# Attention stage: shorter lag between the score pass and the shifted-score, softmax and weighting pipeline

A Trainium2 kernel in raw Bass, reviewed for correctness before it was run.

## The reference

~~~python
import numpy as np
import jax
import jax.numpy as jnp
def _softmax(x, axis=-1):
    return jax.nn.softmax(x, axis=axis)
def _gelu(x):
    return jax.nn.gelu(x, approximate=True)
def _silu(x):
    return jax.nn.silu(x)
def _sigmoid(x):
    return jax.nn.sigmoid(x)
def _layernorm(x, axis=-1, eps=1e-05):
    m = jnp.mean(x, axis=axis, keepdims=True)
    v = jnp.var(x, axis=axis, keepdims=True)
    return (x - m) / jnp.sqrt(v + eps)
def _scatter_add(tgt, idx, src, axis=0):
    return tgt.at[idx].add(src)
def _segment_sum(src, seg, n):
    return jax.ops.segment_sum(src, seg, n)
kernel_name = 'mk_macaron_d2_jaxref_r8_de271d'
def setup_inputs(seed: int=0):
    np.random.seed(seed)
    _w = jnp.asarray
    def _L0_attn_setup():
        import math
        import jax, jax.numpy as jnp
        import numpy as np
        B, S, D, H = (2, 256, 256, 16)
        HD = D // H
        ROPE_BASE = 10000.0
        def _rope_cos_sin(seqlen, dim):
            inv_freq = 1.0 / ROPE_BASE ** (jnp.arange(0, dim, 2, dtype=jnp.float32) / dim)
            t = jnp.arange(seqlen, dtype=jnp.float32)
            freqs = jnp.outer(t, inv_freq)
            return (jnp.cos(freqs), jnp.sin(freqs))
        key = jax.random.key(seed)
        k0, k1, k2 = jax.random.split(key, 3)
        return {'x': jax.random.normal(k0, (B, S, D), dtype=jnp.float32), 'Wqkv': jax.random.normal(k1, (D, 3 * D), dtype=jnp.float32) * 0.02, 'bqkv': jnp.zeros((3 * D,), dtype=jnp.float32), 'Wout': jax.random.normal(k2, (D, D), dtype=jnp.float32) * 0.02, 'bout': jnp.zeros((D,), dtype=jnp.float32)}
    _L0_attn_in = _L0_attn_setup()
    def _L0_ffn_setup():
        import jax, jax.numpy as jnp
        import numpy as np
        NUM_EXPERTS = 8
        TOP_K = 2
        key = jax.random.key(seed)
        ks = jax.random.split(key, 7)
        B, S, H, I, E = (4, 256, 256, 256, NUM_EXPERTS)
        sc = 0.02
        return {'hidden_states': jax.random.normal(ks[0], (B, S, H), dtype=jnp.float32), 'gate_w': jax.random.normal(ks[1], (E, H), dtype=jnp.float32) * sc, 'gate_b': jax.random.normal(ks[2], (E,), dtype=jnp.float32) * sc, 'w1': jax.random.normal(ks[3], (E, 2 * I, H), dtype=jnp.float32) * sc, 'b1': jax.random.normal(ks[4], (E, 2 * I), dtype=jnp.float32) * sc, 'w2': jax.random.normal(ks[5], (E, H, I), dtype=jnp.float32) * sc, 'b2': jax.random.normal(ks[6], (E, H), dtype=jnp.float32) * sc}
    _L0_ffn_in = _L0_ffn_setup()
    def _L1_attn_setup():
        import math
        import jax, jax.numpy as jnp
        import numpy as np
        HID = 256
        H = 16
        HKV = 8
        D = HID // H
        F = D
        SEQ = 256
        BATCH = 2
        THETA = 10000.0
        def _rotate_half(x):
            x1, x2 = (x[..., :x.shape[-1] // 2], x[..., x.shape[-1] // 2:])
            return jnp.concatenate((-x2, x1), axis=-1)
        def _softmax_kernel(x, R):
            n = jnp.sqrt(jnp.sum(x * x, axis=-1, keepdims=True))
            x = x / jnp.maximum(n, 1e-06)
            p = jnp.einsum('...d,ed->...e', x, R)
            feats = jnp.concatenate([jnp.sin(p), jnp.cos(p)], axis=-1)
            return feats / math.sqrt(F)
        key = jax.random.key(seed)
        ks = jax.random.split(key, 10)
        s = lambda k, shape, scale=0.02: jax.random.normal(k, shape, dtype=jnp.float32) * scale
        return {'hidden_states': jax.random.normal(ks[0], (BATCH, SEQ, HID), dtype=jnp.float32), 'Wq': s(ks[1], (HID, HID)), 'bq': s(ks[2], (HID,)), 'Wk': s(ks[3], (HKV * D, HID)), 'bk': s(ks[4], (HKV * D,)), 'Wv': s(ks[5], (HKV * D, HID)), 'bv': s(ks[6], (HKV * D,)), 'Wo': s(ks[7], (HID, HID)), 'bo': s(ks[8], (HID,)), 'rand_matrix': jax.random.normal(ks[9], (F // 2, D), dtype=jnp.float32)}
    _L1_attn_in = _L1_attn_setup()
    def _L1_ffn_setup():
        import jax, jax.numpy as jnp
        import numpy as np
        B, S, D, H = (4, 256, 256, 1024)
        def fwht(x):
            orig_shape = x.shape
            n = orig_shape[-1]
            x = x.reshape(-1, n)
            h = 1
            while h < n:
                xb = x.reshape(-1, n // (2 * h), 2, h)
                a = xb[:, :, 0, :]
                b = xb[:, :, 1, :]
                x = jnp.stack([a + b, a - b], axis=2).reshape(-1, n)
                h *= 2
            scale = jnp.asarray(1.0 / np.sqrt(n), dtype=x.dtype)
            return (x * scale).reshape(orig_shape)
        key = jax.random.key(seed)
        kx, k1, k2, k3 = jax.random.split(key, 4)
        x = jax.random.normal(kx, (B, S, D), dtype=jnp.float32)
        W1 = jax.random.normal(k1, (H, D), dtype=jnp.float32) * (1.0 / np.sqrt(D))
        W2 = jax.random.normal(k2, (D, H), dtype=jnp.float32) * (1.0 / np.sqrt(H))
        W3 = jax.random.normal(k3, (H, D), dtype=jnp.float32) * (1.0 / np.sqrt(D))
        return {'x': x, 'W1': W1, 'W2': W2, 'W3': W3}
    _L1_ffn_in = _L1_ffn_setup()
    _d = {'L0_attn_x': _L0_attn_in['x'], 'L0_attn_Wqkv': _L0_attn_in['Wqkv'], 'L0_attn_bqkv': _L0_attn_in['bqkv'], 'L0_attn_Wout': _L0_attn_in['Wout'], 'L0_attn_bout': _L0_attn_in['bout'], 'L0_ffn_gate_w': _L0_ffn_in['gate_w'], 'L0_ffn_gate_b': _L0_ffn_in['gate_b'], 'L0_ffn_w1': _L0_ffn_in['w1'], 'L0_ffn_b1': _L0_ffn_in['b1'], 'L0_ffn_w2': _L0_ffn_in['w2'], 'L0_ffn_b2': _L0_ffn_in['b2'], 'L1_attn_Wq': _L1_attn_in['Wq'], 'L1_attn_bq': _L1_attn_in['bq'], 'L1_attn_Wk': _L1_attn_in['Wk'], 'L1_attn_bk': _L1_attn_in['bk'], 'L1_attn_Wv': _L1_attn_in['Wv'], 'L1_attn_bv': _L1_attn_in['bv'], 'L1_attn_Wo': _L1_attn_in['Wo'], 'L1_attn_bo': _L1_attn_in['bo'], 'L1_attn_rand_matrix': _L1_attn_in['rand_matrix'], 'L1_ffn_W1': _L1_ffn_in['W1'], 'L1_ffn_W2': _L1_ffn_in['W2'], 'L1_ffn_W3': _L1_ffn_in['W3']}
    _x0 = _d['L0_attn_x']
    _d['L0_attn_x'] = jax.random.normal(jax.random.fold_in(jax.random.key(seed), 1), (4, 512, 256), dtype=_x0.dtype)
    del _x0
    return _d
def reference(L0_attn_x, L0_attn_Wqkv, L0_attn_bqkv, L0_attn_Wout, L0_attn_bout, L0_ffn_gate_w, L0_ffn_gate_b, L0_ffn_w1, L0_ffn_b1, L0_ffn_w2, L0_ffn_b2, L1_attn_Wq, L1_attn_bq, L1_attn_Wk, L1_attn_bk, L1_attn_Wv, L1_attn_bv, L1_attn_Wo, L1_attn_bo, L1_attn_rand_matrix, L1_ffn_W1, L1_ffn_W2, L1_ffn_W3):
    def _L0_attn_ref(x, Wqkv, bqkv, Wout, bout):
        import math
        import jax, jax.numpy as jnp
        import numpy as np
        B, S, D, H = (2, 256, 256, 16)
        HD = D // H
        ROPE_BASE = 10000.0
        def _rope_cos_sin(seqlen, dim):
            inv_freq = 1.0 / ROPE_BASE ** (jnp.arange(0, dim, 2, dtype=jnp.float32) / dim)
            t = jnp.arange(seqlen, dtype=jnp.float32)
            freqs = jnp.outer(t, inv_freq)
            return (jnp.cos(freqs), jnp.sin(freqs))
        b, s, d = x.shape
        hd = d // H
        qkv = (x @ Wqkv + bqkv).reshape(b, s, 3, H, hd)
        q, k, v = (qkv[:, :, 0], qkv[:, :, 1], qkv[:, :, 2])
        cos, sin = _rope_cos_sin(s, hd)
        c = cos[:, None, :]
        si = sin[:, None, :]
        def rot(t):
            t1, t2 = jnp.split(t.astype(jnp.float32), 2, axis=-1)
            return jnp.concatenate([t1 * c - t2 * si, t1 * si + t2 * c], axis=-1).astype(x.dtype)
        q = rot(q)
        k = rot(k)
        scale = 1.0 / math.sqrt(hd)
        scores = jnp.einsum('bthd,bshd->bhts', q, k * scale)
        causal_mask = jnp.triu(jnp.full((s, s), -10000.0, dtype=scores.dtype), 1)
        attn = jax.nn.softmax(scores + causal_mask, axis=-1)
        ctx = jnp.einsum('bhts,bshd->bthd', attn, v).reshape(b, s, d)
        return ctx @ Wout + bout
    def _L0_ffn_ref(hidden_states, gate_w, gate_b, w1, b1, w2, b2):
        import jax, jax.numpy as jnp
        import numpy as np
        NUM_EXPERTS = 8
        TOP_K = 2
        B, S, H = hidden_states.shape
        x = hidden_states.reshape(-1, H)
        logits = x @ gate_w.T + gate_b
        top_vals, top_idx = jax.lax.top_k(logits, TOP_K)
        routing = jax.nn.softmax(top_vals.astype(jnp.float32), axis=-1).astype(x.dtype)
        out = jnp.zeros_like(x)
        E = w1.shape[0]
        for e in range(E):
            h = x @ w1[e].T + b1[e]
            x_glu = h[:, 0::2]
            x_lin = h[:, 1::2]
            y = x_glu * jax.nn.sigmoid(1.702 * x_glu) * (x_lin + 1.0)
            ye = y @ w2[e].T + b2[e]
            we = jnp.sum(routing * (top_idx == e), axis=-1)
            out = out + ye * we[:, None]
        return out.reshape(B, S, H)
    def _L1_attn_ref(hidden_states, Wq, bq, Wk, bk, Wv, bv, Wo, bo, rand_matrix):
        import math
        import jax, jax.numpy as jnp
        import numpy as np
        HID = 256
        H = 16
        HKV = 8
        D = HID // H
        F = D
        SEQ = 256
        BATCH = 2
        THETA = 10000.0
        def _rotate_half(x):
            x1, x2 = (x[..., :x.shape[-1] // 2], x[..., x.shape[-1] // 2:])
            return jnp.concatenate((-x2, x1), axis=-1)
        def _softmax_kernel(x, R):
            n = jnp.sqrt(jnp.sum(x * x, axis=-1, keepdims=True))
            x = x / jnp.maximum(n, 1e-06)
            p = jnp.einsum('...d,ed->...e', x, R)
            feats = jnp.concatenate([jnp.sin(p), jnp.cos(p)], axis=-1)
            return feats / math.sqrt(F)
        b, s, _ = hidden_states.shape
        q = (hidden_states @ Wq.T + bq).reshape(b, s, H, D).transpose(0, 2, 1, 3)
        k = (hidden_states @ Wk.T + bk).reshape(b, s, HKV, D).transpose(0, 2, 1, 3)
        v = (hidden_states @ Wv.T + bv).reshape(b, s, HKV, D).transpose(0, 2, 1, 3)
        inv_freq = 1.0 / THETA ** (jnp.arange(0, D, 2, dtype=jnp.float32) / D)
        freqs = jnp.arange(s, dtype=jnp.float32)[:, None] * inv_freq[None, :]
        emb = jnp.concatenate((freqs, freqs), axis=-1)
        cos = jnp.cos(emb)[None, None, :, :]
        sin = jnp.sin(emb)[None, None, :, :]
        q = q * cos + _rotate_half(q) * sin
        k = k * cos + _rotate_half(k) * sin
        rep = H // HKV
        k = jnp.repeat(k, rep, axis=1)
        v = jnp.repeat(v, rep, axis=1)
        qp = _softmax_kernel(q, rand_matrix)
        kp = _softmax_kernel(k, rand_matrix)
        kv = jnp.einsum('bhsf,bhsd->bsfd', kp, v)
        out = jnp.einsum('bhsf,bsfd->bhsd', qp, kv)
        out = out.reshape(b, s, HID)
        return out @ Wo.T + bo
    def _L1_ffn_ref(x, W1, W2, W3):
        import jax, jax.numpy as jnp
        import numpy as np
        B, S, D, H = (4, 256, 256, 1024)
        def fwht(x):
            orig_shape = x.shape
            n = orig_shape[-1]
            x = x.reshape(-1, n)
            h = 1
            while h < n:
                xb = x.reshape(-1, n // (2 * h), 2, h)
                a = xb[:, :, 0, :]
                b = xb[:, :, 1, :]
                x = jnp.stack([a + b, a - b], axis=2).reshape(-1, n)
                h *= 2
            scale = jnp.asarray(1.0 / np.sqrt(n), dtype=x.dtype)
            return (x * scale).reshape(orig_shape)
        up_gate = jnp.einsum('bsd,hd->bsh', x, W1)
        up_lin = jnp.einsum('bsd,hd->bsh', x, W3)
        hidden = jax.nn.silu(up_gate) * up_lin
        hidden = fwht(hidden)
        out = jnp.einsum('bsh,dh->bsd', hidden, W2)
        return out
    x = L0_attn_x
    x = x + 0.5 * _L0_ffn_ref(_layernorm(x, axis=-1), L0_ffn_gate_w, L0_ffn_gate_b, L0_ffn_w1, L0_ffn_b1, L0_ffn_w2, L0_ffn_b2)
    x = x + _L0_attn_ref(_layernorm(x, axis=-1), L0_attn_Wqkv, L0_attn_bqkv, L0_attn_Wout, L0_attn_bout)
    x = x + 0.5 * _L0_ffn_ref(_layernorm(x, axis=-1), L0_ffn_gate_w, L0_ffn_gate_b, L0_ffn_w1, L0_ffn_b1, L0_ffn_w2, L0_ffn_b2)
    x = x + 0.5 * _L1_ffn_ref(_layernorm(x, axis=-1), L1_ffn_W1, L1_ffn_W2, L1_ffn_W3)
    x = x + _L1_attn_ref(_layernorm(x, axis=-1), L1_attn_Wq, L1_attn_bq, L1_attn_Wk, L1_attn_bk, L1_attn_Wv, L1_attn_bv, L1_attn_Wo, L1_attn_bo, L1_attn_rand_matrix)
    x = x + 0.5 * _L1_ffn_ref(_layernorm(x, axis=-1), L1_ffn_W1, L1_ffn_W2, L1_ffn_W3)
    return x
_drawn_inputs = setup_inputs
def setup_inputs(seed=0):
    import zlib
    import numpy as np
    out = dict(_drawn_inputs(seed))
    spreads = {'L0_attn_bqkv': (0.0, 0.1), 'L0_attn_bout': (0.0, 0.1)}
    factors = {'L0_attn_Wqkv': 4.117,
     'L0_ffn_gate_b': 7.598,
     'L0_ffn_b1': 8.0,
     'L0_ffn_b2': 3.501,
     'L1_attn_bq': 8.0,
     'L1_attn_bk': 8.0,
     'L1_attn_bv': 8.0,
     'L1_attn_bo': 3.24}
    for name, (base, spread) in spreads.items():
        noise = np.random.default_rng([zlib.crc32(name.encode()), seed]).standard_normal(out[name].shape)
        drawn = base * np.exp(spread * noise) if base else spread * noise
        out[name] = jnp.asarray(drawn.astype(out[name].dtype))
    for name, factor in factors.items():
        out[name] = (out[name] * factor).astype(out[name].dtype)
    return out
~~~

## The kernel before

This version passed the check below.

Parts that the change does not touch are left out, as marked.

~~~python
from contextlib import ExitStack
import numpy as np
import concourse.bass as bass
from concourse import mybir
ALU = mybir.AluOpType
ACT = mybir.ActivationFunctionType
F32 = mybir.dt.float32
F32R = mybir.dt.float32r
U32 = mybir.dt.uint32
I32 = mybir.dt.int32
AX_X = mybir.AxisListType.X
P = 128
BATCH, SEQ, D = 4, 512, 256
TOKENS = BATCH * SEQ
TILES = TOKENS // P
BATCH_P = P // BATCH
BT = SEQ // P
KC = D // P
EPS = 1e-5
E, I = 8, 256
IC = I // P
HID = 1024
HC = HID // P
H, HD = 16, 16
HALF = HD // 2
HKV = 8
MASK = -10000.0
SK = 64
NB = 2 * -(-((2 * TOKENS + E * (P - 1)) // P) // 2)
PAIRS = NB // 2
REAL = 2 * TOKENS
LO_ROW = 32
ROUND_P = 1.5 * 2.0 ** 23 * P
REC_W1 = KC * 2 * I
REC_W2 = IC * D
REC = REC_W1 + REC_W2 + 2 * IC
# ... lines 37 to 40 left out
class Semaphores:
# ... lines 42 to 44 left out
    def __call__(self, name):
        self.held.append(self.nc.alloc_semaphore(name=f"{self.tag}_{name}"))
# ... lines 47 to 179 left out
def program(nc, ins, out):
    with ExitStack() as ctx:
        sb = lambda n, shape, dt=F32: ctx.enter_context(nc.sbuf_tensor(n, shape, dt))
        sem = lambda n: ctx.enter_context(nc.semaphore(n))
        g = Shared()
        g.ps = ctx.enter_context(nc.psum_tensor("ps", [P, 8, 512], F32))
        g.x = sb("x", [P, TILES, D])
        g.turned_dram = [nc.dram_tensor(f"x_turned{n}", (TOKENS, D), F32, kind="Internal").ap() for n in range(2)]
# ... lines 188 to 213 left out
        g.low_dram = nc.dram_tensor("low_weights", (E // 2, P, REC_W1 + REC_W2), F32, kind="Internal").ap()
        g.route_dram = nc.dram_tensor("route_rows", (2 * TILES, P), F32, kind="Internal").ap()
        g.xn_dram = nc.dram_tensor("xn_rows", (TOKENS, D), F32, kind="Internal").ap()
        g.made_dram = nc.dram_tensor("made_rows", (REAL + NB * P, D), F32, kind="Internal").ap()
# ... lines 218 to 221 left out
        upper = lambda c, n, shape: [c.enter_context(nc.sbuf_tensor(f"{n}{q}", shape, F32R, side="right"))
# ... lines 223 to 242 left out
        ctx.enter_context(nc.sbuf_tensor("w_space", [P, one], F32, side="right"))
# ... lines 244 to 276 left out
class Region:
    def __init__(self, nc, ctx, name, size):
# ... lines 279 to 281 left out
        ctx.enter_context(nc.sbuf_tensor(name, [P, size // 4], F32))
# ... lines 283 to 319 left out
def experts_stage(nc, g, ins, which, x_dram, f):
    with ExitStack() as ctx:
        tag = f"moe{which}"
        sb = lambda n, shape, dt=F32: ctx.enter_context(nc.sbuf_tensor(f"{tag}_{n}", shape, dt))
# ... lines 324 to 343 left out
        AHEAD = 3
# ... lines 345 to 385 left out
        LOADED = E // 2 if which == 1 else 0
# ... lines 387 to 420 left out
        Y_BANK, O_BANK = g.ps[:, 6, :], g.ps[:, 7, :]
# ... lines 422 to 939 left out
                if j + 1 < PAIRS:
                    low_x(j + 1)
                if j < PAIRS:
                    gate(j)
                    product(j)
                if 1 <= j <= PAIRS:
                    low_y(j - 1)
                if 0 <= j - 2 < len(jobs):
                    low_later(j - 2)
            if which == 0:
                dve.wait_ge(route_done, 2)
                nc.vector.tensor_scalar(route[:, :, :], route[:, :, :], 0.5, None, ALU.mult)
            if which == 1:
                dve.wait_ge(w3_hi, 1)
                nc.vector.tensor_tensor(g.w3[1][:, :, :], w3_raw[:, :, :], f32(g.w3[0][:, :, :]), ALU.subtract)
                for b in range(BATCH):
                    dve.wait_ge(x_here[b], 16)
                dve.wait_ge(route_here, 16)
                add_rows(nc, g, f, dve, 0, 0)
                add_rows(nc, g, f, dve, 0, 1)
                dve.wait_ge(f.combined, 2)
                f.first_norm.stats(dve, 0, x_block(0))
                add_rows(nc, g, f, dve, 1, 0)
                f.first_norm.normalise(dve, 0, x_block(0))
                add_rows(nc, g, f, dve, 1, 1)
                f.first_norm.low(dve, 0, 0, f.xt[0][:, 0, :, :], f.xt[1][:, 0, :, :])
                dve.wait_ge(w2_hi, 1)
def attention_stage(nc, g, ins):
    with ExitStack() as ctx:
        sb = lambda n, shape, dt=F32: ctx.enter_context(nc.sbuf_tensor(f"att_{n}", shape, dt))
        sem = Semaphores(nc, ctx, "att")
        early = Region(nc, ctx, "att_early", 2 * 3 * D * 4 + BATCH * 2 * BT * D * 4)
        b_src = early("b_src", [P, 3 * D])
        b_hi = early("b_hi", [P, 3 * D], F32R)
        early.again()
        probs = early("probs", [P, 3, 2, 1280])
        summed = early("summed", [P, BT, SEQ])
        turns = Region(nc, ctx, "att_turns", 8192)
        xn = turns("xn", [P, BT, D])
        rot = turns("rot", [P, 2, 2 * D])
        turns.again()
        g.xn = turns("after_xn", [P, 2, BT, D])
        xt = [sb(f"xt{q}", [P, KC, SEQ], F32R) for q in range(2)]
        ct = [sb(f"ct{q}", [P, KC, SEQ], F32R) for q in range(2)]
        b_row = sb("b_row", [P, 3 * D], F32R)
        bout = sb("bout", [P, D])
        b_v = sb("b_v", [P, KC])
        rope_c = sb("rope_c", [P, BT, HD])
        rope_s = sb("rope_s", [P, BT, HD])
        mask = sb("mask", [P, SEQ])
        qk = sb("qk", [P, 2, 2 * D])
        part_b = sb("part_b", [P, 2, 2 * D])
        v = sb("v", [P, 2, BT, H, HD + 1])
        q_stack = sb("q_stack", [P, 2, BT, H, SK], F32R)
        k_stack = sb("k_stack", [P, 2, BT, H, SK], F32R)
        qt = sb("qt", [P, 4, SEQ], F32R)
        kt = sb("kt", [P, 4, SEQ], F32R)
        inv_sum = sb("inv_sum", [P, BT, H])
        context = sb("context", [P, BT, D])
        consts, zeroed, ready, cleared = sem("consts"), sem("zeroed"), sem("ready"), sem("cleared")
        b_hi_done, b_row_done = sem("b_hi_done"), sem("b_row_done")
        bv_hi_done, bv_lo_done, bv_ps, bout_done = sem("bv_hi_done"), sem("bv_lo_done"), sem("bv_ps"), sem("bout_done")
        combined = sem("combined")
        xn_done, xt_ps, xhi_done, xlo_done = sem("xn_done"), sem("xt_ps"), sem("xhi_done"), sem("xlo_done")
        qk_ps, qk_out, v_ps, v_out = sem("qk_ps"), sem("qk_out"), sem("v_ps"), sem("v_out")
        a_done, b_done, rot_done, hi_done, lo_done = (
            sem("a_done"), sem("b_done"), sem("rot_done"), sem("hi_done"), sem("lo_done"))
        q_ps, q_out, k_ps, k_out = sem("q_ps"), sem("q_out"), sem("k_ps"), sem("k_out")
        shift_here = [sem(f"shift_here{q}") for q in range(2)]
        s_ps, max_done, st_ps, exp_done, causal = sem("s_ps"), sem("max_done"), sem("st_ps"), sem("exp_done"), sem("causal")
        pv_done, sum_out, sum_turned, inv_done, context_done = (
            sem("pv_done"), sem("sum_out"), sem("sum_turned"), sem("inv_done"), sem("context_done"))
        ct_ps, chi_done, clo_done, out_ps, x_biased, x_added = (
            sem("ct_ps"), sem("chi_done"), sem("clo_done"), sem("out_ps"), sem("x_biased"), sem("x_added"))
        x_stored = sem("x_stored")
        xn_stored = [sem(f"xn_stored{b}") for b in range(BATCH)]
        norm = Norm(nc, sem, g, "norm", BATCH)
        after = Norm(nc, sem, g, "after", 2)
        choice = Choice(nc, sem, g, after, lambda q, b: xt[q][:, :, :], qk[0:2 * E, :, :], 2)
        STEPS = 3
        WIDTH = (H // 2) * STEPS
        ALL = BATCH * WIDTH
        LAG = 7
        SCORES = ((0, 1), (2,), (3,))
        SHIFTED = ((0,), (1,), (2, 3))
        PAIR = H // 2
        CARRY = 2
        part = lambda j: sum((BT - a) * P for a in range(j))
        LAST = BATCH - 1
        AFTER = ((5, LAST * WIDTH + 1), (5, LAST * WIDTH + 7), (5, None), (2, None))
        bank_of = lambda m: AFTER[m][0]
        PIECES_OF = {2 * WIDTH + 3: (0, (0, 1)), 2 * WIDTH + 4: (0, (2,)), 2 * WIDTH + 6: (0, (3,)),
                     2 * WIDTH + 10: (0, (BT,)), 2 * WIDTH + 21: (0, (BT + 2,)), 2 * WIDTH + 22: (0, (BT + 3,)),
                     3 * WIDTH + 1: (1, (0, 1)), 3 * WIDTH + 2: (1, (2, 3)), 3 * WIDTH + 3: (1, (BT,)),
                     3 * WIDTH + 5: (1, (BT + 2,)), 3 * WIDTH + 6: (1, (BT + 3,)),
                     ALL + 1: (2, range(BT + 1)), ALL + 3: (2, (BT + 2, BT + 3))}
        RSTD_AT = {2 * WIDTH + 11: 0, 3 * WIDTH + 4: 1, ALL + 2: 2}
        GROUP_TURNS = {ALL + 2: (0, 4), ALL + 4: (1, 4), ALL + 7: (2, 1)}
        def at_step(t, offset):
            return [m for m, (_, begin) in enumerate(AFTER) if begin is not None and t == begin + offset]
        block = ctx.enter_context(nc.Block())
        @block.sync
        def _(sp):
            row = lambda ap: ap.rearrange("(a n) -> a n", a=1)
            sp.dma_start(rope_c[:, :, :], ins["rope_c"]).then_inc(consts, 16)
            sp.dma_start(rope_s[:, :, :], ins["rope_s"]).then_inc(consts, 16)
            sp.dma_start(mask[:, :], ins["mask"]).then_inc(consts, 16)
            sp.dma_start(bout[:, :], row(ins["bout"]).partition_broadcast(P)).then_inc(consts, 16)
            for k in range(KC):
                sp.dma_start(b_v[:, k:k + 1], ins["bqkv"][2 * D + k * P:2 * D + (k + 1) * P]
                             .rearrange("(p a) -> p a", a=1)).then_inc(consts, 16)
            sp.wait_ge(zeroed, 1)
            for r in (0, LO_ROW):
                sp.dma_start(b_src[r:r + 1, :], row(ins["bqkv"])).then_inc(consts, 16)
            load_back(sp, g, 1)
            for b in range(2, BATCH):
                sp.wait_ge(g.back_here[b - 2], 32)
                load_back(sp, g, b)
            def place_shift(w):
                sp.wait_ge(q_out, w + CARRY + 1)
                for a in range(2):
                    at = 64 * a + 3 * HD
                    sp.dma_start(f32(qt[at:at + 1, w % 4, :]), f32(qt[at + 1:at + 2, (w + CARRY) % 4, :])) \
                        .then_inc(shift_here[w % 2], 16)
            def store_x(b):
                sp.wait_ge(x_added, 2 * b + 2)
                sp.dma_start(by_tiles(g.turned_dram[0], b), g.x[:, b * BT:(b + 1) * BT, :]).then_inc(x_stored, 16)
            def store_xn(b):
                sp.wait_ge(after.xn_done, b + 1)
                sp.dma_start(by_tiles(g.xn_dram[:, :], b), g.xn[:, b % 2, :, :]).then_inc(xn_stored[b], 16)
            for w in range(BATCH * PAIR):
                place_shift(w)
            for b in range(2, BATCH):
                store_x(b)
                store_xn(b)
            sp.wait_ge(x_stored, 16 * BATCH)
            for b in range(BATCH):
                sp.wait_ge(xn_stored[b], 16)
        CONSTS = 16 * 8
        @block.gpsimd
        def _(pool):
            nc.gpsimd.memset(b_src[:, :], 0.0).then_inc(zeroed, 1)
            for q in range(2):
                nc.gpsimd.memset(f32(k_stack[:, q, :, :, 3 * HD:SK]), 1.0)
                nc.gpsimd.memset(f32(q_stack[:, q, :, :, 3 * HD:SK]), 0.0)
                last = nc.gpsimd.memset(v[:, q, :, :, HD:HD + 1], 1.0)
            last.then_inc(ready, 1)
            norm.rstd(pool, 0)
            pool.wait_ge(consts, CONSTS)
            def biased(b):
                pool.wait_ge(xn_done, b + 1)
                pool.wait_ge(bout_done, 1)
                rows = g.x[:, b * BT:(b + 1) * BT, :]
                nc.gpsimd.tensor_tensor(rows, rows, bout[:, :].unsqueeze(1).to_broadcast([P, BT, D]), ALU.add) \
                    .then_inc(x_biased, 1)
            def swapped(n):
                pool.wait_ge(qk_out, n + 1)
                if n >= 2:
                    pool.wait_ge(rot_done, n - 1)
                src = qk[:, n % 2, :].rearrange("p (h s e) -> p h s e", s=2, e=HALF)
                dst = part_b[:, n % 2, :].rearrange("p (h s e) -> p h s e", s=2, e=HALF)
                for s in range(2):
                    last = nc.gpsimd.tensor_tensor(
                        dst[:, :, s, :], src[:, :, 1 - s, :],
                        rope_s[:, n % BT, s * HALF:(s + 1) * HALF].unsqueeze(1).to_broadcast([P, 2 * H, HALF]),
# ... lines 1105 to 1125 left out
            norm.rstd(pool, 1)
            for t in range(ALL + LAG + 1):
                b, u = t // WIDTH, t % WIDTH
                front = b + 1
                if LAG < t:
                    keep_causal(t - LAG - 1)
                if front < BATCH:
                    if u == 7:
# ... lines 1134 to 1156 left out
        def _(pe):
# ... lines 1158 to 1163 left out
            PIECES = 7
            STEPS_K = [(k, a, c) for k in range(KC) for a, c in ((0, 0), (0, 1), (1, 0))]
# ... lines 1166 to 1222 left out
            def shifted(t):
# ... lines 1224 to 1226 left out
                for a in range(2):
# ... lines 1228 to 1235 left out
                    last.then_inc(st_ps, 1)
            def weigh(group, j):
                b = group // 4
                if j == BT - 1:
# ... lines 1240 to 1245 left out
                    h = 4 * (group % 4) + c
                    last = nc.tensor.matmul(g.ps[32 * c:32 * c + HD + 1, 7, j * P:SEQ], v[:, b % 2, j, h, :],
                                            probs[:, w % 3, a, part(j):part(j) + SEQ - j * P],
                                            start=(j == BT - 1), stop=(j == 0), skip_group_check=True)
                if j == 0:
                    last.then_inc(pv_done, 1)
            def turn_sums(b, i, bank):
                if i == 0:
                    pe.wait_ge(sum_out, 4 * b + 4)
                for q in range(4):
                    last = nc.tensor.transpose(g.ps[:, bank, q * P:(q + 1) * P], summed[:, q, i * P:(i + 1) * P],
                                               g.ident[:, :])
                last.then_inc(sum_turned, 1)
            def turn_group(q, bank):
                pe.wait_ge(sum_out, 4 * LAST + q + 1)
                for i in range(BT):
                    last = nc.tensor.transpose(g.ps[:, bank, i * P:(i + 1) * P], summed[:, q, i * P:(i + 1) * P],
                                               g.ident[:, :])
                last.then_inc(sum_turned, 1)
            def turn_context(b, k, bank):
                pe.wait_ge(context_done, 4 * b + (2 * k + 2 if b == LAST else 4))
                for i in range(BT):
                    last = nc.tensor.transpose(g.ps[:, bank, i * P:(i + 1) * P], context[:, i, k * P:(k + 1) * P],
                                               g.ident[:, :])
                last.then_inc(ct_ps, 1)
            def project_half(b, half, bank):
                pe.wait_ge(clo_done, 2 * b + 2)
                steps = [(k, a, c) for k in range(KC) for a, c in ((0, 0), (0, 1), (1, 0))]
                for i in range(2):
                    t = 2 * half + i
                    for q, (k, a, c) in enumerate(steps):
                        last = nc.tensor.matmul(g.ps[:, bank, i * D:(i + 1) * D], ct[a][:, k, t * P:(t + 1) * P],
                                                g.wout[c][:, k, :], start=(q == 0), stop=(q == len(steps) - 1))
                last.then_inc(out_ps, 1)
            def project_last(k, half, bank):
                pe.wait_ge(clo_done, 2 * LAST + k + 1)
                for i in range(2):
                    t = 2 * half + i
                    for a, c in ((0, 0), (0, 1), (1, 0)):
                        last = nc.tensor.matmul(g.ps[:, bank, i * D:(i + 1) * D], ct[a][:, k, t * P:(t + 1) * P],
                                                g.wout[c][:, k, :], start=(k == 0 and i == 0 and a == 0 and c == 0),
                                                stop=(k == KC - 1 and i == 1 and a == 1), skip_group_check=True)
                if k == KC - 1:
                    last.then_inc(out_ps, 1)
            def turn_after(m):
                if m == 0:
                    pe.wait_ge(x_added, 2 * (BATCH - 2))
                elif m == 1:
                    pe.wait_ge(choice.gates_out, 1)
                    pe.wait_ge(choice.logits_added, 1)
                else:
                    pe.wait_ge(x_added, 2 * (m + 1))
                after.turn(pe, m, bank_of(m))
            pe.wait_ge(g.back_here[0], 32)
            spin(nc, g, 0, 26)
            turn_x(0, 0, 0)
            turn_x(0, 1, 1)
            pe.wait_ge(b_row_done, 1)
            for i in range(BT):
                if i >= 2:
                    pe.wait_ge(qk_out, i - 1)
                    pe.wait_ge(v_out, i - 1)
                project_qk(0, i, 2 + i % 2)
                project_v(0, i, 5 + i % 2)
            project_b_v()
            for i in (2, 3):
                pe.wait_ge(lo_done, i)
                spin(nc, g, 0, 10)
            turn_q(0)
            turn_k(0)
            for t in range(ALL + LAG + 5):
                b, u = t // WIDTH, t % WIDTH
                s, step = t // STEPS, t % STEPS
                if t == 0:
                    pe.wait_ge(xlo_done, 2)
                    pe.wait_ge(bout_done, 1)
                if t == LAG:
                    pe.wait_ge(qk_out, 4)
                if t < ALL:
                    scores(t)
                if LAG <= t < ALL + LAG:
                    shifted(t - LAG)
                if 14 <= t and (t - 14) // 6 < 4 * BATCH:
                    if (t - 14) % 6 == 0:
                        weigh((t - 14) // 6, 3)
                        weigh((t - 14) // 6, 2)
                    elif (t - 14) % 6 == 1:
                        weigh((t - 14) // 6, 1)
                        weigh((t - 14) // 6, 0)
                if step == 0 and s + 1 < BATCH * PAIR + CARRY:
                    turn_q(s + 1)
                elif step == 1 and s + 1 < BATCH * PAIR:
                    turn_k(s + 1)
                front, tail = b + 1, b - 1
                if front < BATCH:
                    if u == 0:
                        pe.wait_ge(v_out, 4 * b + 4 if b == 0 else 4 * b + 3)
                        if b >= 2:
                            pe.wait_ge(x_added, 2 * (b - 2) + 1)
                        turn_x(front, 0, 5)
                    elif u == 1:
                        pe.wait_ge(v_out, 4 * b + 4)
                        if b >= 2:
                            pe.wait_ge(x_added, 2 * (b - 2) + 2)
                        turn_x(front, 1, 6)
                    elif u == 2:
                        project_qk(front, 0, 5, range(0, 2))
                    elif u == 3:
                        project_qk(front, 0, 5, range(2, 3))
                    elif u == 4:
                        project_qk(front, 0, 5, range(3, 6))
                    elif u == 5:
                        project_qk(front, 0, 5, range(6, 7))
                        project_qk(front, 1, 6, range(0, 4))
                    elif u == 6:
                        project_qk(front, 1, 6, range(4, 7))
                    elif u == 7:
                        pe.wait_ge(qk_out, 4 * front + 1)
                        project_qk(front, 2, 5, range(0, 3))
                    elif u == 8:
                        project_qk(front, 2, 5, range(3, 5))
                    elif u == 9:
                        project_qk(front, 2, 5, range(5, 6))
                    elif u == 10:
                        project_qk(front, 2, 5, range(6, 7))
                        pe.wait_ge(qk_out, 4 * front + 2)
                        project_qk(front, 3, 6, range(0, 2))
                    elif u == 11:
                        project_qk(front, 3, 6, range(2, 7))
                    elif u == 12:
                        pe.wait_ge(qk_out, 4 * front + 3)
                        project_v(front, 0, 5)
                    elif u == 13:
                        pe.wait_ge(qk_out, 4 * front + 4)
                        project_v(front, 1, 6)
                    elif u == 18:
                        pe.wait_ge(v_out, 4 * front + 1)
                        if tail >= 0:
                            pe.wait_ge(context_done, 4 * tail + 3)
                        project_v(front, 2, 5)
                    elif u == 21:
                        pe.wait_ge(v_out, 4 * front + 2)
                        if tail >= 0:
                            pe.wait_ge(clo_done, 2 * tail + 1)
                        project_v(front, 3, 6)
                if 0 <= tail < BATCH - 1:
                    if u == 14:
                        if front < BATCH:
                            pe.wait_ge(v_out, 4 * front + 1)
                        else:
                            pe.wait_ge(choice.gates_out, 2)
                        turn_sums(tail, 0, 5)
                    elif u == 15:
                        if front < BATCH:
                            pe.wait_ge(v_out, 4 * front + 2)
                        else:
                            pe.wait_ge(choice.logits_added, 2)
                        turn_sums(tail, 1, 6)
                    elif u == 16:
                        pe.wait_ge(context_done, 4 * tail + 1)
                        turn_sums(tail, 2, 5)
                    elif u == 17:
                        pe.wait_ge(context_done, 4 * tail + 2)
                        turn_sums(tail, 3, 6)
                    elif u == 19:
                        turn_context(tail, 0, 6)
                    elif u == 20:
                        if front < BATCH:
                            pe.wait_ge(v_out, 4 * front + 3)
                        turn_context(tail, 1, 5)
                    elif u == 22:
# ... lines 1417 to 1457 left out
        def _(act):
# ... lines 1459 to 1498 left out
            BESIDE = {2 * WIDTH + 2: (store_x, 0), 3 * WIDTH: (store_xn, 0), 3 * WIDTH + 2: (store_x, 1),
                      3 * WIDTH + 8: (store_xn, 1)}
            def exponentials(t):
                w, step = t // STEPS, t % STEPS
                n = sum(SEQ - j * P for j in SHIFTED[step])
                at = part(SHIFTED[step][0])
                if step == 0 and w >= 3:
                    act.wait_ge(pv_done, (w - 3) // 2 + 1)
                for a in range(2):
                    act.wait_ge(st_ps, 2 * t + a + 1)
                    nc.scalar.activation(probs[:, w % 3, a, at:at + n], g.ps[:, 2 + a, 0:n], ACT.Exp,
                                         scale=HD ** -0.5).then_inc(exp_done, 1)
            def out_sums(group):
                act.wait_ge(pv_done, group + 1)
                if group >= 4:
                    act.wait_ge(sum_turned, 4 * (group // 4))
                nc.scalar.activation(summed[:, group % 4, :], g.ps[:, 7, :], ACT.Copy).then_inc(sum_out, 1)
            def high_context(b, k, bank):
                act.wait_ge(ct_ps, 2 * b + k + 1)
                if b:
                    act.wait_ge(out_ps, 2 * b)
                nc.scalar.activation(ct[0][:, k, :], g.ps[:, bank, :], ACT.Copy).then_inc(chi_done, 1)
            def high_after(m):
                if m == 0:
                    act.wait_ge(v_ps, 4 * BATCH)
                else:
                    act.wait_ge(choice.gates_ps, m)
                after.high(act, m, bank_of(m), xt[0][:, :, :])
            act.wait_ge(consts, CONSTS)
            nc.scalar.activation(b_hi[:, :], b_src[:, :], ACT.Copy).then_inc(b_hi_done, 1)
            nc.scalar.activation(ct[0][:, :, 0:P], b_v[:, :].unsqueeze(2).to_broadcast([P, KC, P]), ACT.Copy) \
                .then_inc(bv_hi_done, 1)
            high_x(0, 0, 0)
            high_x(0, 1, 1)
            act.wait_ge(ready, 1)
            out_qk(0, 0, 2)
            out_v(0, 0, 5)
            for i in range(1, BT):
                out_qk(0, i, 2 + i % 2)
                out_v(0, i, 5 + i % 2)
                high(0, i - 1)
            high(0, BT - 1)
            out_q(0)
            for t in range(ALL + LAG + 5):
                b, u = t // WIDTH, t % WIDTH
                s, step = t // STEPS, t % STEPS
                front, tail = b + 1, b - 1
                if step == 1 and s + 1 < BATCH * PAIR + CARRY:
                    out_q(s + 1)
                if front < BATCH:
                    if u == 1:
                        high_x(front, 0, 5)
                    elif u == 2:
                        high_x(front, 1, 6)
                    elif u == 6:
                        out_qk(front, 0, 5)
                    elif u == 7:
                        out_qk(front, 1, 6)
                    elif u == 10:
                        high(front, 0)
                    elif u == 11:
                        out_qk(front, 2, 5)
                        high(front, 1)
                    elif u == 12:
                        out_qk(front, 3, 6)
                    elif u == 13:
                        out_v(front, 0, 5)
                    elif u == 14:
                        out_v(front, 1, 6)
                    elif u == 15:
                        high(front, 2)
                    elif u == 16:
                        high(front, 3)
                    elif u == 19:
                        out_v(front, 2, 5)
                    elif u == 22:
                        out_v(front, 3, 6)
                if 0 <= tail < BATCH - 1:
                    if u == 20:
                        high_context(tail, 0, 6)
                    elif u == 21:
                        high_context(tail, 1, 5)
                if 17 <= t and (t - 17) % 6 == 0 and (t - 17) // 6 < 4 * BATCH - 1:
                    out_sums((t - 17) // 6)
                if LAG <= t < ALL + LAG:
                    exponentials(t - LAG)
                if t in BESIDE:
                    store, batch = BESIDE[t]
                    store(batch)
                if t == ALL + 7:
                    high_context(LAST, 0, 4)
                for m in at_step(t, 3):
                    choice.out_of_gates(act, m, bank_of(m))
                for m in at_step(t, 1):
                    high_after(m)
            out_sums(4 * BATCH - 1)
            high_after(2)
            high_context(LAST, 1, 4)
            choice.out_of_gates(act, 2, bank_of(2))
            high_after(LAST)
            choice.out_of_gates(act, LAST, bank_of(LAST))
        @block.vector
        def _(dve):
            tiles = lambda b: (lambda i: g.x[:, b * BT + i, :])
            def normalise(b):
                dve.wait_ge(norm.rstd_done, b + 1)
                if b:
                    dve.wait_ge(xt_ps, 2 * b)
                for i in range(BT):
                    last = nc.vector.tensor_scalar(xn[:, i, :], g.x[:, b * BT + i, :], g.bn2[:, b, i, 0:1],
                                                   g.rstd[:, b, i:i + 1], ALU.subtract, ALU.mult)
                last.then_inc(xn_done, 1)
            def low_x(b, k, bank):
                dve.wait_ge(xhi_done, 2 * b + k + 1)
                nc.vector.tensor_tensor(xt[1][:, k, :], g.ps[:, bank, :], f32(xt[0][:, k, :]), ALU.subtract) \
                    .then_inc(xlo_done, 1)
            def rope_a(n):
                dve.wait_ge(qk_out, n + 1)
                if n >= 2:
                    dve.wait_ge(lo_done, n - 1)
                heads = lambda t: t[:, n % 2, :].rearrange("p (h d) -> p h d", d=HD)
                nc.vector.tensor_tensor(heads(rot), heads(qk),
                                        rope_c[:, n % BT, :].unsqueeze(1).to_broadcast([P, 2 * H, HD]), ALU.mult) \
                    .then_inc(a_done, 1)
            def rotate(n):
                dve.wait_ge(a_done, n + 1)
                dve.wait_ge(b_done, n + 1)
                nc.vector.tensor_tensor(rot[:, n % 2, :], rot[:, n % 2, :], part_b[:, n % 2, :], ALU.add) \
                    .then_inc(rot_done, 1)
            def out_k(w):
                dve.wait_ge(k_ps, w + 1)
                if w >= 4:
                    dve.wait_ge(st_ps, 2 * STEPS * (w - 3))
                nc.vector.tensor_copy(kt[:, w % 4, :], g.ps[:, 4, :]).then_inc(k_out, 1)
            def maxima(t):
                w, step = t // STEPS, t % STEPS
                b, hp = (w + CARRY) // PAIR, (w + CARRY) % PAIR
                for a in range(2):
                    dve.wait_ge(s_ps, 2 * t + a + 1)
                    col = 0
                    for i in SCORES[step]:
                        n = (i + 1) * P
                        last = nc.vector.tensor_tensor_reduce(
                            g.ps[:, a, col:col + n], g.ps[:, a, col:col + n], mask[:, SEQ - n:SEQ],
                            -1.0, 3.0e38, ALU.add, ALU.min, q_stack[:, b % 2, i, 2 * hp + a, 3 * HD + 1:3 * HD + 2])
                        col += n
                    last.then_inc(max_done, 1)
            def normalise_sums(b, i, bank):
                n = 4 * b + i
                dve.wait_ge(sum_turned, n + 1)
                if b and i == 0:
                    dve.wait_ge(ct_ps, 2 * b)
                sums = g.ps[:, bank, :].rearrange("p (h e) -> p h e", e=32)
                nc.vector.reciprocal(inv_sum[:, i, :], sums[:, :, HD]).then_inc(inv_done, 1)
                dve.wait_ge(inv_done, n + 1)
                nc.vector.tensor_tensor(context[:, i, :].rearrange("p (h d) -> p h d", d=HD), sums[:, :, 0:HD],
                                        inv_sum[:, i, :].unsqueeze(2).to_broadcast([P, H, HD]), ALU.mult) \
                    .then_inc(context_done, 1)
            def normalise_group(q, bank):
                n = 4 * LAST + q
                dve.wait_ge(sum_turned, n + 1)
                if q == 0:
                    dve.wait_ge(ct_ps, 2 * LAST)
                sums = g.ps[:, bank, :].rearrange("p (i c e) -> p i c e", i=BT, e=32)
                mine = inv_sum[:, q, :].rearrange("p (i c) -> p i c", i=BT)
                nc.vector.reciprocal(mine, sums[:, :, :, HD]).then_inc(inv_done, 1)
# ... lines 1665 to 1752 left out
            out_k(0)
            for t in range(ALL + LAG + 5):
                b, u = t // WIDTH, t % WIDTH
                s, step = t // STEPS, t % STEPS
# ... lines 1757 to 1839 left out
def hadamard_stage(nc, g, ins, which, out, stored, f):
    with ExitStack() as ctx:
        tag = f"had{which}"
        sb = lambda n, shape, dt=F32: ctx.enter_context(nc.sbuf_tensor(f"{tag}_{n}", shape, dt))
# ... lines 1844 to 1864 left out
        BLOCKS = P // HD
        UNITS = HC * BATCH
        LATE = {(0, 3): (2, 0), (0, 5): (2, 1), (0, 7): (3, 0), (1, 3): (3, 1)}
# ... lines 1868 to 2090 left out
def features_stage(nc, g, ins, f):
    QK = 3
    QKH = H + HKV
    ANG = P // HD * HALF
    N2 = QK * ANG
    V0 = 256
    GROUPS = BATCH
    LEAD = 8
    RING = (0, 1, 7)
    TWO_PI = 2.0 * np.pi
    ROUND = 1.5 * 2.0 ** 23
    with ExitStack() as ctx:
        sb = lambda n, shape, dt=F32: ctx.enter_context(nc.sbuf_tensor(f"fea_{n}", shape, dt))
# ... lines 2104 to 2135 left out
        STEPS = range(-LEAD, TILES + 3)
# ... lines 2137 to 2344 left out
        def _(dve):
# ... lines 2346 to 2386 left out
            def shift(t):
                dve.wait_ge(summed, t + 1)
                flat = sums[:, t % 2, :, :].rearrange("p k h -> p (k h)")
                nc.vector.tensor_scalar(flat, flat, HALF / 2.0, None, ALU.subtract).then_inc(shifted, 1)
            def weigh(t):
                dve.wait_ge(shifted, t + 1)
                if t >= 2:
# ... lines 2394 to 2398 left out
            for s in STEPS:
# ... lines 2400 to 2412 left out
                if is_tile(s):
                    weigh(s)
                if a == 0 and gr:
                    norm.stats(dve, gr, x_tile(gr))
# ... lines 2417 to 2443 left out
def _laid_out(a):
# ... lines 2445 to 2456 left out
    sixteens = lambda r: c(np.tile(r.reshape(1, BATCH_P, TILES, HD), (BATCH, 1, 1, 1)).reshape(P, TILES, HD)
# ... lines 2458 to 2475 left out
def kernel(**inputs):
# ... lines 2477 to 2483 left out
    for name, a in laid.items():
        arrays[f"in_{name}"] = _np.ascontiguousarray(a)
        ins[name] = nc.dram_tensor(f"in_{name}", a.shape, _mybir.dt.from_np(a.dtype), kind="ExternalInput").ap()
    out = nc.dram_tensor("out_x", (BATCH, SEQ, D), F32, kind="ExternalOutput").ap()
# ... lines 2488 to 2491 left out
~~~

## The change

The attention stage runs the scores of a head pair, turns their row maxima into a shift row, and `LAG` steps later recomputes the scores already shifted so that ScalarE can exponentiate them. The change shortens this lag from 7 steps to 6. The weighting matmuls (`weigh`) and the evacuation of their sums (`out_sums`) move one step earlier to keep their distance from the exponentials. The pipeline should fill sooner and drain one step earlier, with unchanged arithmetic.

~~~diff
--- before.py
+++ after.py
@@ -1018,9 +1018,9 @@
         choice = Choice(nc, sem, g, after, lambda q, b: xt[q][:, :, :], qk[0:2 * E, :, :], 2)
         STEPS = 3
         WIDTH = (H // 2) * STEPS
         ALL = BATCH * WIDTH
-        LAG = 7
+        LAG = 6
         SCORES = ((0, 1), (2,), (3,))
         SHIFTED = ((0,), (1,), (2, 3))
         PAIR = H // 2
         CARRY = 2
@@ -1324,15 +1324,15 @@
                 if t < ALL:
                     scores(t)
                 if LAG <= t < ALL + LAG:
                     shifted(t - LAG)
-                if 14 <= t and (t - 14) // 6 < 4 * BATCH:
-                    if (t - 14) % 6 == 0:
-                        weigh((t - 14) // 6, 3)
-                        weigh((t - 14) // 6, 2)
-                    elif (t - 14) % 6 == 1:
-                        weigh((t - 14) // 6, 1)
-                        weigh((t - 14) // 6, 0)
+                if 13 <= t and (t - 13) // 6 < 4 * BATCH:
+                    if (t - 13) % 6 == 0:
+                        weigh((t - 13) // 6, 3)
+                        weigh((t - 13) // 6, 2)
+                    elif (t - 13) % 6 == 1:
+                        weigh((t - 13) // 6, 1)
+                        weigh((t - 13) // 6, 0)
                 if step == 0 and s + 1 < BATCH * PAIR + CARRY:
                     turn_q(s + 1)
                 elif step == 1 and s + 1 < BATCH * PAIR:
                     turn_k(s + 1)
@@ -1577,10 +1577,10 @@
                     if u == 20:
                         high_context(tail, 0, 6)
                     elif u == 21:
                         high_context(tail, 1, 5)
-                if 17 <= t and (t - 17) % 6 == 0 and (t - 17) // 6 < 4 * BATCH - 1:
-                    out_sums((t - 17) // 6)
+                if 16 <= t and (t - 16) % 6 == 0 and (t - 16) // 6 < 4 * BATCH - 1:
+                    out_sums((t - 16) // 6)
                 if LAG <= t < ALL + LAG:
                     exponentials(t - LAG)
                 if t in BESIDE:
                     store, batch = BESIDE[t]
~~~

## The check

The check is the build for the chip, then a run in the instruction-level simulator with its race detector on. The run must end, and the outputs must be finite and agree with the reference within bounds. The ways it can end:

A. it passes
B. a data race: two accesses to the same memory (SBUF, PSUM or DRAM) that nothing orders, a PSUM bank conflict among them
C. a semaphore race: a wait that different increments can meet, or an increment or clear that is not ordered with a wait and can change what the wait sees
D. deadlock or hang: instructions wait on each other for ever, whether the build finds the cycle, the simulator stops, or the run times out
E. NaN or inf turns up in an output or on the way
F. wrong values: finite, but they differ from the reference by more than the check allows
G. a read of memory that was never written or still holds another tile's data, or an access out of bounds
H. the build refuses the kernel: no space, an operand or instruction that the hardware rules do not allow, or a check of the builder such as low-precision accumulation
I. the chip stops the program with an error

## The review, before the run

Constants: `WIDTH` = 24 and `ALL` = 96. The stages that move are `shifted`, `exponentials`, `keep_causal`, `weigh` and `out_sums`. Everything keyed on `u` stays where it was, so the risk lies where a moved stage waits on a fixed one.

**Moved against moved: safe.**
- Group g needs windows 2g and 2g+1. The last `shifted` is at TensorE step 6g+11, its exponential at ScalarE step 6g+11, and `keep_causal` at Pool step 6g+12. `weigh` is at 6g+13 and 6g+14. The distances are unchanged.
- `probs` has three slots. `exponentials` for w = 3 is at step 15, after `weigh(0, 0)` at 14.
- Bank 7: `out_sums(g)` is at 16+6g and the next `weigh` at 19+6g, as far apart as before.

**Shift row: safe.** For window w, `turn_q(w+2)` is at TensorE step 3w+3 and `out_q(w+2)` at ScalarE step 3w+4. `place_shift(w)` follows, and `shifted(3w)` is now at 3w+6. There is one step less to hide the DMA, but no cycle.

**Rings: safe.** `kt` slots wait on `st_ps`, and those increments now come one step earlier. `v` of batch b-1 is last read at u = 8, while `out_v` overwrites it from u = 13.

**Ends: safe.** The last `weigh` is at step 104 and the loop ends at 106. `GROUP_TURNS` at 98, 100 and 103 lie within range. `out_sums(14)` is at step 100, and group 15 is handled after the loop.

**`summed`: moved against fixed.** It has four slots, and `out_sums` guards their reuse with `act.wait_ge(sum_turned, 4 * (group // 4))`. The increments come from `turn_sums(tail, i, ...)` on TensorE at the fixed u = 14, 15, 16 and 17.

For batch 1, `out_sums(4)` needs `sum_turned` ≥ 4. The fourth increment is `turn_sums(0, 3, 6)` at u = 17, which is TensorE step t = 41.

- Before: `out_sums(4)` was at ScalarE step 41. TensorE at 41 first ran `shifted(34)`, which needs bank 2+a free of `exponentials(33)`, done at ScalarE step 40. No cycle.
- After: `out_sums(4)` is at ScalarE step 16 + 24 = 40. In the loop body it stands before `exponentials(t - LAG)`, so `exponentials(34)` at step 40 queues behind it.
- TensorE at step 40 runs `shifted(34)` and `turn_sums(0, 2, 5)`, bringing `sum_turned` to 3.
- TensorE at step 41 reaches `shifted(35)` before `turn_sums(0, 3, 6)`. It writes `g.ps[:, 2 + a, ...]`, the same two banks that `exponentials(34)` reads on every step.

The opening lines of `shifted` are not shown. With one bank per half and 384 or 512 columns per step, the working version must wait there on `exp_done` from the preceding exponential. That increment is stuck behind `out_sums(4)`.

The cycle is therefore: ScalarE `out_sums(4)` → `turn_sums(0, 3, 6)` → TensorE's in-order `shifted(35)` → `exp_done` of `exponentials(34)` → ScalarE behind `out_sums(4)`. Neither engine can advance. Pool, VectorE and the SP queue then run dry. No data or timing enters into it, and batches 2 and 3 have the same shape at steps 64 and 88.

Had `shifted` no such wait, the result would be a bank 2/3 race instead, but the earlier version passed the race detector with these same banks.

**Other letters.** Operands, shapes, dtypes and allocations are untouched, so build refusal and NaN are unlikely. Before step 40 the relative order of all moved work is as it was, so no earlier race appears. `if t == LAG: pe.wait_ge(qk_out, 4)` still guards banks 2 and 3, and all four increments are issued before ScalarE's main loop.

Least trusted place: `out_sums((t - 16) // 6)` against `turn_sums(tail, 3, 6)` at u = 17.

A 4%, B 3%, C 1%, D 90%, E 0.5%, F 0.5%, G 0.5%, H 0.3%, I 0.2%.

Forecast: D.

## The result

The version deadlocked.

~~~text
DeadlockException: Deadlock detected!
simulate(): machine quiescent with 39 timeline(s) still parked — deadlock:
  core 0 I-18430: parked on DeviceAcquire { device: Engine { engine: DVE, component: WAIT_STAGE }, role: OTHER, parts: DeviceParts { mask: 65535, mode: 0 } }
  core 0 I-18431: parked on DeviceAcquire { device: Engine { engine: DVE, component: WAIT_STAGE }, role: OTHER, parts: DeviceParts { mask: 65535, mode: 0 } }
  core 0 I-18432: parked on DeviceAcquire { device: Engine { engine: DVE, component: WAIT_STAGE }, role: OTHER, parts: DeviceParts { mask: 65535, mode: 0 } }
  core 0 I-18433: parked on DeviceAcquire { device: Engine { engine: DVE, component: WAIT_STAGE }, role: OTHER, parts: DeviceParts { mask: 65535, mode: 0 } }
  core 0 I-4364: parked on SemWait { wait: SyncWait { sync_type: semaphore, id: 129, ant_name: Some("att_q_out"), wait_mode: sem_ge_imm, wait_value: Some(16), wait_reg: None }, receive_overhead_ns: 0 }
  core 0 I-4609: parked on SemWait { wait: SyncWait { sync_type: semaphore, id: 137, ant_name: Some("att_exp_done"), wait_mode: sem_ge_imm, wait_value: Some(70), wait_reg: None }, receive_overhead_ns: 35 }
  core 0 I-4611: parked on DeviceAcquire { device: Engine { engine: Pool, component: WAIT_STAGE }, role: OTHER, parts: DeviceParts { mask: 65535, mode: 0 } }
  core 0 I-5758: parked on DeviceAcquire { device: Engine { engine: PE, component: WAIT_STAGE }, role: OTHER, parts: DeviceParts { mask: 65535, mode: 0 } }
  core 0 I-5758: parked on SemWait { wait: SyncWait { sync_type: semaphore, id: 137, ant_name: Some("att_exp_done"), wait_mode: sem_ge_imm, wait_value: Some(69), wait_reg: None }, receive_overhead_ns: 29 }
  core 0 I-5759: parked on DeviceAcquire { device: Engine { engine: PE, component: WAIT_STAGE }, role: OTHER, parts: DeviceParts { mask: 65535, mode: 0 } }
  core 0 I-5761: parked on DeviceAcquire { device: Engine { engine: PE, component: WAIT_STAGE }, role: OTHER, parts: DeviceParts { mask: 65535, mode: 0 } }
  core 0 I-5762: parked on DeviceAcquire { device: Engine { engine: PE, component: WAIT_STAGE }, role: OTHER, parts: DeviceParts { mask: 65535, mode: 0 } }
  core 0 I-5764: parked on DeviceAcquire { device: Engine { engine: PE, component: WAIT_STAGE }, role: OTHER, parts: DeviceParts { mask: 65535, mode: 0 } }
  core 0 I-5765: parked on DeviceAcquire { device: Engine { engine: PE, component: WAIT_STAGE }, role: OTHER, parts: DeviceParts { mask: 65535, mode: 0 } }
  core 0 I-5766: parked on DeviceAcquire { device: Engine { engine: PE, component: WAIT_STAGE }, role: OTHER, parts: DeviceParts { mask: 65535, mode: 0 } }
[cut]
~~~

## The repair

A later version passed the same check. Against the failing version:

~~~diff
--- before.py
+++ after.py
@@ -1572,20 +1572,20 @@
                     elif u == 19:
                         out_v(front, 2, 5)
                     elif u == 22:
                         out_v(front, 3, 6)
                 if 0 <= tail < BATCH - 1:
                     if u == 20:
                         high_context(tail, 0, 6)
                     elif u == 21:
                         high_context(tail, 1, 5)
-                if 16 <= t and (t - 16) % 6 == 0 and (t - 16) // 6 < 4 * BATCH - 1:
-                    out_sums((t - 16) // 6)
+                if 17 <= t and (t - 17) % 6 == 0 and (t - 17) // 6 < 4 * BATCH - 1:
+                    out_sums((t - 17) // 6)
                 if LAG <= t < ALL + LAG:
                     exponentials(t - LAG)
                 if t in BESIDE:
                     store, batch = BESIDE[t]
                     store(batch)
                 if t == ALL + 7:
                     high_context(LAST, 0, 4)
                 for m in at_step(t, 3):
                     choice.out_of_gates(act, m, bank_of(m))
~~~

## Why

The fault is `out_sums` at its new step, set against `turn_sums`, which did not move. `out_sums(group)` for group 4 and later reuses a slot of `summed`. After its wait on `pv_done` it waits with `act.wait_ge(sum_turned, 4 * (group // 4))`. For group 4 that value is 4.

Each `turn_sums(0, i, ...)` gives one increment. On TensorE they run at u = 14, 15, 16 and 17 of batch 1, which are steps 38 to 41. The fourth is therefore at TensorE step 41.

The changed line `if 16 <= t and (t - 16) % 6 == 0 ...` places `out_sums(4)` at ScalarE step 16 + 24 = 40. In that loop body it stands before `exponentials(t - LAG)`, which at step 40 with `LAG = 6` is `exponentials(34)`.

**ScalarE, in code order.** `exponentials(33)` at step 39 brings `exp_done` to 68. `out_sums(4)` at step 40 comes next. `exponentials(34)` follows and would bring `exp_done` to 70.

**TensorE, in code order.** `turn_sums(0, 2, 5)` at step 40 brings `sum_turned` to 3. At step 41 `shifted(35)` comes before `turn_sums(0, 3, 6)`.

`shifted(35)` writes the two banks that `exponentials(34)` reads, so it waits for that exponential. `exponentials(34)` is behind `out_sums(4)`. `out_sums(4)` waits for `turn_sums(0, 3, 6)`, which is behind `shifted(35)`. The cycle is closed, and no timing or data enters into it.

The message fits in three places:
- TensorE is parked on `att_exp_done` with value 69. The first half of step 34 gives 2 × 34 + 1 = 69.
- `att_exp_done` with value 70 is the second half of step 34. Pool's parked queue fits `keep_causal(34)`, whose wait is not printed.
- `att_q_out` with value 16 fits `place_shift(13)`, which waits for w + CARRY + 1. The sixteenth increment is `out_q(15)` at ScalarE step 43, past the stall.

In the working version `out_sums(4)` stood at ScalarE step 41, and TensorE at 41 ran `shifted(34)`. Of the exponentials, that needed only those up to `exponentials(33)`, already issued at ScalarE step 40.

The repair restores `if 17 <= t and (t - 17) % 6 == 0 ...` and `out_sums((t - 17) // 6)`, and changes nothing else. `out_sums(4)` is again at ScalarE step 41, after `exponentials(34)` at step 40. TensorE can then pass `shifted(35)` and reach `turn_sums(0, 3, 6)`. This is a cure: the cycle is gone and the wait that protects `summed` is kept.

`LAG = 6` and the earlier `weigh` steps remain in the version that passed, so neither is a fault by itself. On paper the cycle does not depend on the lag: with `out_sums(4)` at step 40, `exponentials(40 - LAG)` stands behind it and `shifted(41 - LAG)` needs that exponential, with `LAG` at 7 as well as at 6.

The same pattern recurs on paper at steps 64 and 88, with `out_sums(8)` and `out_sums(12)` one step before `turn_sums(1, 3, 6)` and `turn_sums(2, 3, 6)`. The run stopped before either. Placing `out_sums` after `exponentials` within the step would break the cycle by the same reasoning; not run.

Two links of the cycle are not printed: ScalarE's own parked wait, which would lie in the cut part of the message, and the code of the wait in `shifted`, most of whose body is left out. The wait on `sum_turned` at the ScalarE end is therefore deduced from the code and confirmed by the repair. The DVE entries name no semaphore, so nothing is read from them.

## On a chip

It would hang on a chip too, because the semaphore waits form a cycle that no timing can open. This rests on the code, on the tool's message for the wait in `shifted`, and on the Trainium skill: its page "PSUM — Partial Sum Buffer" says that ScalarE's queue is strict FIFO and that matmuls start and complete in program order, and its page "Debugging Trainium Hangs" lists an unsatisfiable set of semaphore waits as a cause of hangs.

## The review in hindsight

The review was right in both letter and cause. The deciding step was to sort the work into stages that move with the lag and stages fixed to `u`, and then test each wait that crosses from one to the other. That singled out `out_sums((t - 16) // 6)` against `turn_sums(tail, 3, 6)`.

It then placed both in code order at steps 40 and 41 on their engines, and noticed that `out_sums` stands before `exponentials` in ScalarE's loop body. Its prediction that `shifted(35)` would be held by `exponentials(34)` agrees with the printed wait on `att_exp_done` for 69.

The wait in `shifted` was not visible. The review said so and argued from bank use that the working version must have it, which the message bears out.

One sentence is loose: "Before step 40 the relative order of all moved work is as it was". That holds among the moved stages but not against the fixed ones, such as `turn_q` and `out_q`, to which the moved stages now stand one step nearer. Nothing in the result depended on it.

## What to carry to other kernels

When a pipeline lag changes, separate the stages that move with it from those pinned to a fixed step, and check each wait that crosses between the two groups. For each such wait, write down the step and the place within the step of the waiter and of the increment it needs. Then look at what stands behind the waiter in its queue and in front of that increment in the other engine's queue. If the work in front needs the work behind, the two in-order queues deadlock, even though every semaphore count is right.
